# A change to a kernel

A Trainium2 kernel in raw Bass. Each change is traced through the code before it is run; then its result is given, and at the end why.

## The inputs

From the reference program:

~~~python
kernel_name = 'mk_macaron_d1_jaxref_r4_257eb4'
_drawn_inputs = setup_inputs
def setup_inputs(seed: int=0):
    np.random.seed(seed)
    _w = jnp.asarray
    def _L0_attn_setup():
        import jax, jax.numpy as jnp
        import numpy as np
        MASK_VAL = -1000000000.0
        D_MODEL = 256
        N_HEADS = 16
        key = jax.random.key(seed)
        ks = jax.random.split(key, 7)
        b, n, d = (2, 512, D_MODEL)
        def xavier(k, shape):
            fan_in, fan_out = (shape[1], shape[0])
            lim = float(np.sqrt(6.0 / (fan_in + fan_out)))
            return jax.random.uniform(k, shape, jnp.float32, -lim, lim)
        return {'x': jax.random.normal(ks[0], (b, n, d), jnp.float32), 'Wq': xavier(ks[1], (d, d)), 'bq': jnp.zeros((d,), jnp.float32), 'Wkv': xavier(ks[2], (2 * d, d)), 'bkv': jnp.zeros((2 * d,), jnp.float32), 'Wo': xavier(ks[3], (d, d)), 'bo': jnp.zeros((d,), jnp.float32)}
    _L0_attn_in = _L0_attn_setup()
    def _L0_ffn_setup():
        import jax, jax.numpy as jnp
        import numpy as np
        CAPACITY_FACTOR = 1.25
        key = jax.random.key(seed)
        ks = jax.random.split(key, 6)
        B, S, H, E = (4, 1024, 256, 8)
        scale = 1.0 / np.sqrt(H)
        return {'tokens': jax.random.normal(ks[0], (B, S, H), dtype=jnp.float32), 'gate_w': jax.random.normal(ks[1], (E, H), dtype=jnp.float32) * scale, 'w1': jax.random.normal(ks[2], (E, H, H), dtype=jnp.float32) * scale, 'b1': jax.random.normal(ks[3], (E, H), dtype=jnp.float32) * 0.01, 'w2': jax.random.normal(ks[4], (E, H, H), dtype=jnp.float32) * scale, 'b2': jax.random.normal(ks[5], (E, H), dtype=jnp.float32) * 0.01}
    _L0_ffn_in = _L0_ffn_setup()
    _d = {'L0_attn_x': _L0_attn_in['x'], 'L0_attn_Wq': _L0_attn_in['Wq'], 'L0_attn_bq': _L0_attn_in['bq'], 'L0_attn_Wkv': _L0_attn_in['Wkv'], 'L0_attn_bkv': _L0_attn_in['bkv'], 'L0_attn_Wo': _L0_attn_in['Wo'], 'L0_attn_bo': _L0_attn_in['bo'], 'L0_ffn_gate_w': _L0_ffn_in['gate_w'], 'L0_ffn_w1': _L0_ffn_in['w1'], 'L0_ffn_b1': _L0_ffn_in['b1'], 'L0_ffn_w2': _L0_ffn_in['w2'], 'L0_ffn_b2': _L0_ffn_in['b2']}
    _x0 = _d['L0_attn_x']
    _d['L0_attn_x'] = jax.random.normal(jax.random.fold_in(jax.random.key(seed), 1), (8, 1024, 256), dtype=_x0.dtype)
    del _x0
    return _d
def setup_inputs(seed=0):
    import zlib
    import numpy as np
    out = dict(_drawn_inputs(seed))
    spreads = {'L0_attn_bq': (0.0, 0.8), 'L0_attn_bkv': (0.0, 0.1), 'L0_attn_bo': (0.0, 0.1)}
    factors = {}
    for name, (base, spread) in spreads.items():
        noise = np.random.default_rng([zlib.crc32(name.encode()), seed]).standard_normal(out[name].shape)
        drawn = base * np.exp(spread * noise) if base else spread * noise
        out[name] = jnp.asarray(drawn.astype(out[name].dtype))
    for name, factor in factors.items():
        out[name] = (out[name] * factor).astype(out[name].dtype)
    return out
~~~

## The kernel

This version passes the check below. Parts that the changes do not touch are left out, as marked.

~~~python
import concourse.bass as bass
from concourse import mybir
from contextlib import ExitStack
FP32 = mybir.dt.float32
BF16 = mybir.dt.bfloat16
INT32 = mybir.dt.int32
ALU = mybir.AluOpType
ACT = mybir.ActivationFunctionType
AX = mybir.AxisListType
ADD_REDUCE = bass.bass_isa.ReduceOp.add
B, S, D = 8, 1024, 256
H, HD = 16, 16
HG, NG = 4, 4
P = 128
TB = S // P
NT = B * TB
DC = D // P
CW = 512
CT = CW // P
NCH = B * S // CW
TOP2_EARLY = (B - 1) * TB - CT
LOADS = 4
E = 8
CAP = int(1.25 * B * S / E)
EPS = 1e-5
KROWS = 6 * HD
MPARTS = 3
MROWS = MPARTS * HG
VW = HD + 1
BIG = 3.0e38
NU = 48
NGRP = NU // HG
RUNS = ((0, 3, 0), (3, 2, 1), (5, 1, 2))
STACK_DMAS = 2 * len(RUNS)
PLACE = {
    "v": (5, 9, 18, 21), "otr3": (1, 12), "qk3": (15, 24), "x_norm": (8, 24), "xt": (27, 30, 38, 44),
    "bo": (8, 20, 28, 36), "ont": (1, 10, 20, 30), "wo": (7, 16, 25, 36), "otr0": (13, 33), "qk0": (4, 23),
    "otr1": (0, 9), "qk1": (5, 26), "gate0": (4, 19, 23, 31, 43),
    "otr2": (1, 9), "qk2": (5, 22), "gate1": (4, 18, 26, 31, 37),
    "end": (24, 26, 29, 32, 35), "top2": 17,
    "mtr": (8, 7, 5, 7),
}
PROLOGUE_FIRST, PROLOGUE_STEP = 2, 9
NORM_STEP = 1
NORM_LAG = 9
Q2_LAG, Q3_LAG = 3, 5
MFIN_PARTS = 5
OEV_AT = 0
EARLY = 15
def group_shape(g):
    if g < CT:
        return 0, g, g * P, True
    jb = g - CT
    return 1, jb, max(0, jb - CT) * P, jb >= CT
def max_units():
    full = [(ib, h, 0, CW, False) for ib in range(CT, TB) for h in range(HG)]
    diag = [(ib, h, ib // CT * CW, (ib % CT + 1) * P, True) for ib in range(TB) for h in range(HG)]
    out = []
    for i, f in enumerate(full):
        out += [f, diag[2 * i], diag[2 * i + 1]]
    return out
MAX_UNITS = max_units()
def step_plan(hg, prev, nxt):
    extra = {}
    def put(u, *events):
        extra.setdefault(u, []).extend(events)
    def norm_jobs(kind, c, u):
        for t in range(CT):
            put(u + NORM_STEP * t, ("lnstat", kind, c, t))
            put(u + NORM_LAG + NORM_STEP * t, ("lnnorm", kind, c, t))
        put(u + NORM_STEP * CT - NORM_STEP + 1, ("lnaggr", kind, c))
    def project():
        hq = (hg + NG - 1) % NG
        for c, u in enumerate(PLACE[f"qk{hq}"]):
            put(u, ("use", "qk", hq, c))
            put(u + Q2_LAG, ("q2", hq, c))
            put(u + Q3_LAG, ("q3", hq, c))
    def heads_out():
        hq = (hg + NG - 1) % NG
        for c, u in enumerate(PLACE[f"otr{hq}"]):
            put(u, ("use", "otr", hq, c))
    def gate_jobs(c):
        norm, *units = PLACE[f"gate{c}"]
        norm_jobs("last", c, norm)
        for u, job in zip(units, (("xg", c, 0), ("xg", c, 1), ("lg", c), ("lt", c, "last"))):
            put(u, ("use",) + job)
# ... lines 87 to 110 left out
        for u, job in zip(PLACE["end"], (("otr", 3, 0), ("ont", 0), ("wo", 0, "this"), ("ont", 1),
                                                 ("wo", 1, "this"))):
            put(u, ("use",) + job)
        norm_jobs("this", 0, NU - 1 - NORM_LAG - NORM_STEP * (CT - 1))
        put(PLACE["top2"], ("top2",))
    if hg < NG - 1 or nxt:
        for k in range(MFIN_PARTS):
            put(NU - EARLY + k, ("mfin", k))
        put(NU - EARLY + PLACE["mtr"][hg], ("use", "mtr", 0), ("use", "mtr", 1))
    plan = []
    for g in range(NGRP):
        for h in range(HG):
            plan.append(("st", g, h))
            if h == 0 and not (hg == 0 and not prev and g < 2):
                plan.append(("pv", (g - 2) % NGRP))
# ... lines 126 to 133 left out
def batch_plan(prev, nxt):
    return [e for hg in range(NG) for e in step_plan(hg, prev, nxt)]
def prologue_plan():
    def project(hq, c):
        return [(3, "use", "qk", hq, c), (3, "q2", hq, c), (3, "q3", hq, c)]
    plan = project(0, 0) + project(0, 1) + [(3, "use", "v", j) for j in range(4)]
    halves = [(hq, c) for hq in range(1, NG) for c in range(2)]
    for u in range(NU + EARLY):
        if u == NU:
            plan += [(3, "mfin", k) for k in range(MFIN_PARTS)]
        plan.append((3, "s", 1 + u // NU, u % NU))
        for i, half in enumerate(halves):
            first = PROLOGUE_FIRST + i * PROLOGUE_STEP
            plan += [job for job, at in zip(project(*half), (first, first + 7, first + 9)) if at == u]
        if u == NU + 2:
            plan += [(3, "use", "mtr", 0), (3, "use", "mtr", 1)]
    return plan
def epilogue_plan():
    def use(*a):
        return (0, "use") + a
    def norm(c):
        return ([(0, "lnstat", "last", c, t) for t in range(CT)] + [(0, "lnaggr", "last", c)]
                + [(0, "lnnorm", "last", c, t) for t in range(CT)])
    plan = [(0, "pv", NGRP - 2), (0, "pv", NGRP - 1), (0, "oev", 1), use("xg", 0, 0), use("xg", 0, 1),
            use("otr", 3, 1), use("ont", 2), use("lg", 0), use("wo", 2, "last"), use("ont", 3),
            use("lt", 0, "last"), use("wo", 3, "last"), (0, "out")]
    return plan + norm(1) + [use("xg", 1, 0), use("xg", 1, 1), use("lg", 1), use("lt", 1, "last")]
BATCH = {"last": -1, "this": 0, "next": 1}
def count(plan, kind):
    return sum(e[1] == kind for e in plan)
def make_sections():
    before = {"use": 0, "lnaggr": NCH, "lnnorm": CT * NCH}
    out = []
    for plan, times, b in ((prologue_plan(), 1, -1), (batch_plan(False, True), 1, 0),
                           (batch_plan(True, True), B - 2, 1), (batch_plan(True, False), 1, B - 1),
                           (epilogue_plan(), 1, B)):
        out.append((plan, times, b, dict(before)))
        for k in before:
            before[k] += times * count(plan, k)
    return out, before
SECTIONS, COUNTS_AFTER = make_sections()
def walk(eng, handle):
    for plan, times, b0, start in SECTIONS:
        def events(b):
            seen = dict.fromkeys(start, 0)
            for hg, kind, *a in plan:
                def n(k, more=0):
                    if times == 1:
                        return start[k] + seen[k] + more
                    per = count(plan, k)
                    return b * per + (start[k] + seen[k] + more - per * b0)
                handle(b, n, hg, kind, *a)
                if kind in seen:
                    seen[kind] += 1
# ... lines 188 to 192 left out
def wait(eng, sem, value):
    if not isinstance(value, int) or value > 0:
        eng.wait_ge(sem, value)
def program(nc, x, wqk_t, wv_t, wo_t, bqk, bv, bo, gate_t, w1_t, b1, w2_t, b2, out):
    with ExitStack() as ctx:
        ctx.enter_context(nc.allow_non_contiguous_dma(reason="biases and gate columns"))
        def sb(name, shape, dt=FP32):
            return ctx.enter_context(nc.sbuf_tensor(name, shape, dt))
        def pb(name):
            return ctx.enter_context(nc.psum_tensor(name, [P, CW], FP32))
        def sem(name):
            return ctx.enter_context(nc.semaphore(name))
# ... lines 205 to 226 left out
        q_stack = sb("q_stack", [P, NG, HG, S], BF16)
# ... lines 228 to 230 left out
        o_raw = sb("o_raw", [P, S])
        sum_inv = sb("sum_inv", [P, CT * HG, 1])
        o_tok = sb("o_tok", [P, TB, D])
        o_t = sb("o_t", [P, DC, 2 * P])
        max_diag = sb("max_diag", [P, 2, HG, TB])
        max_full = sb("max_full", [P, 2, HG, CT])
        max_rest = sb("max_rest", [P, HG, TB])
        max_parts = sb("max_parts", [P, MPARTS, HG, TB], BF16)
        row_of_head = sb("row_of_head", [32, HG, 1], BF16)
        lg_t = sb("lg_t", [P, P])
        logits = sb("logits", [P, NT, E])
        rank = sb("rank", [P, 1, E])
        counts = sb("counts", [P, E])
# ... lines 244 to 247 left out
        def gate_tables(wide, narrow):
            return ([w[:, 0:NT * E].rearrange("p (t e) -> p t e", e=E) for w in wide]
                    + [narrow[:, i * NT:(i + 1) * NT].rearrange("p (t e) -> p t e", e=1) for i in range(2)])
# ... lines 251 to 266 left out
        misc = pb("misc")
        misc16 = misc[:, :].bitcast(BF16)
        gate_bank = ((*st_bank, s_bank[0]), (s_bank[1], s_bank[2], o_bank, misc))
        part_dram = nc.dram_tensor("part_dram", [NG, 2, 3, HG * HD, S], BF16, kind="Internal").ap()
# ... lines 271 to 277 left out
        misc_free = sem("misc_free")
# ... lines 279 to 281 left out
        rest_ready = sem("rest_ready")
# ... lines 283 to 288 left out
        sel_done = sem("sel_done")
        pv_done = sem("pv_done")
        o_out = sem("o_out")
        s_full = sem("s_full")
        max_done = sem("max_done")
        mparts_ready = sem("mparts_ready")
        max_rows_set = sem("max_rows_set")
        max_rows_ready = sem("max_rows_ready")
        bo_added = sem("bo_added")
        out_written = sem("out_written")
        counted = sem("counted")
        totalled = sem("totalled")
        flag_ready = sem("flag_ready")
        baton = [sem(f"baton{i}") for i in range(2)]
        moe_weights_in = [sem(f"moe_weights_in{i}") for i in range(2)]
        wait_passed = {name: sem(f"wait_passed_{name}") for name in ("sync", "gpsimd", "vector")}
        WEIGHT_DMAS = 6
        CONSTS = 2
        STACK_IN = 16 * STACK_DMAS
        GATE_TURNS, CHUNK_TURNS, EXPERT_TURNS = 3, 5, 5
        TURNS = CHUNK_TURNS + E * EXPERT_TURNS
        def lin(b, k, c):
            return b * k + c
        def passed(eng, name):
            eng.sem_inc(wait_passed[name], 1)
        def x_tiles(t0, n):
            return x_all[:, bass.ds(t0, n), :]
        def row_out(t, width):
            return misc[:, t * width:(t + 1) * width]
        def vector_stats(t, tile):
            nc.vector.bn_stats(stats[:, t, :], x_tiles(tile, 1)[:, 0, :])
        def vector_aggregate(eng):
            eng.drain()
            for t in range(CT):
                last = nc.vector.bn_aggr(mean_var[:, t, :], stats[:, t, :])
            return last
        def vector_normalise(t, tile, dst=xn):
            return nc.vector.tensor_scalar(dst[:, t, :], x_tiles(tile, 1)[:, 0, :], mean_var[:, t, 0:1],
                                           rstd[:, t:t + 1], ALU.subtract, ALU.mult)
        def pool_rstd(eng, fenced, value):
            nc.gpsimd.tensor_scalar_add(rstd[:, :], mean_var[:, :, 1], EPS).then_inc(fenced, 1)
            eng.wait_ge(fenced, value)
            return nc.gpsimd.tensor_tensor(rstd[:, :], rstd[:, :], neg_half[:, :], ALU.pow)
# ... lines 332 to 338 left out
        def gate_xt_of(chunk, odd):
            if isinstance(chunk, int) and chunk < S // CW:
                return x_t[:, :, chunk * CW:(chunk + 1) * CW]
            return gate_xt[odd]
        def gate_pipeline(eng, stages, body):
            def peeled(i):
                body(i % LOADS, {k: i - k for k in range(stages) if 0 <= i - k < NCH})
            for i in range(LOADS):
                peeled(i)
            with eng.Fori(1, NCH // LOADS) as four:
                for slot in range(LOADS):
                    body(slot, {k: four * LOADS + (slot - k) for k in range(stages)})
            for i in range(NCH, NCH + stages - 1):
                peeled(i)
        moe_rstd_sum = [sem(f"moe_rstd_sum{i}") for i in range(2)]
        def tensor_gate_logits(bank, xt):
            for dc in range(DC):
                for t in range(CT):
                    last = nc.tensor.matmul(bank[32 * t:32 * t + 32, 0:P], w_gate[:, dc, :],
                                            xt[:, dc, t * P:(t + 1) * P], start=dc == 0, stop=dc == DC - 1)
            return last
        def tensor_transpose_tiles(dst, src, t0):
            for dc in range(DC):
                for t in range(2):
                    i = 2 * dc + t
                    last = nc.tensor.transpose(dst[:, i * P:(i + 1) * P],
                                               src[:, t0 + t, dc * P:(dc + 1) * P], ident[:, :])
            return last
        def pair_view(bank):
            return bank[:, :].rearrange("p (c t) -> p c t", c=DC)
        def logits_view(bank):
            return bank[:, 0:P].rearrange("p (t e) -> p t e", t=CT)[:, :, 0:E]
        def moe_value(c, e, turn):
            if e is None:
                return c * TURNS + (GATE_TURNS + turn)
            return c * TURNS + (e * EXPERT_TURNS + (GATE_TURNS + CHUNK_TURNS + turn))
# ... lines 375 to 396 left out
        def _(eng):
# ... lines 398 to 407 left out
            def moe_sync(layer):
                def expert(c, e):
                    eng.wait_ge(baton[layer], moe_value(c, e, 0))
                    passed(eng, "sync")
                    for dst, src in ((w1_e, w1_t[bass.ds(e, 1), :, :].rearrange("e (c p) f -> p (e c) f", p=P)),
                                     (w2_e, w2_t[bass.ds(e, 1), :, :].rearrange("e (c p) f -> p (e c) f", p=P)),
                                     (b1_e, b1[bass.ds(e, 1), :].rearrange("e (c p) -> p (e c)", p=P)),
                                     (b2_e, b2[bass.ds(e, 1), :].partition_broadcast(P))):
                        eng.dma_start(dst, src).then_inc(moe_weights_in[layer], 16)
                moe_experts(eng, layer, None, None, expert)
            def handle(b, n, hg, kind, *a):
                if kind == "q3":
                    hq, c = a
                    m = (4, hq if hg == 0 else hq + NG)
                    eng.wait_ge(part3_ready, lin(b, 2 * m[0], 2 * m[1] + c + 1))
                    passed(eng, "sync")
                    if c == 0:
                        wait(eng, stack_in[hq], lin(b, STACK_IN, 0 if hg == 0 else STACK_IN))
                    for qk in range(2):
                        eng.dma_start(part_dram[hq, qk, :, :, c * CW:(c + 1) * CW].rearrange("k p c -> p k c"),
                                      parts[qk * HG * HD:(qk + 1) * HG * HD, c, :, :]).then_inc(parts_out[c], 16)
                    if c == 1:
                        for half in range(2):
                            eng.wait_ge(parts_out[half], lin(b, 32 * m[0], 32 * m[1] + 32))
                            passed(eng, "sync")
                        wait(eng, pv_done, lin(b, NGRP * m[0], NGRP * (m[1] - 3)))
                        for r, times, part in RUNS:
                            rows = slice(r * HD, (r + times) * HD)
                            eng.dma_start(q_stack[rows, hq, :, :].rearrange("r h c -> r (h c)"),
                                          part_dram[hq, 0, 0:times, :, :].rearrange("k (d h) c -> (k d) (h c)", h=HG))\
                               .then_inc(stack_in[hq], 16)
                            eng.dma_start(k_stack[rows, hq, :, :].rearrange("r h c -> r (h c)"),
                                          part_dram[hq, 1, part, :, :].rearrange("(d h) c -> d (h c)", h=HG)
                                          .partition_broadcast(times)).then_inc(stack_in[hq], 16)
                elif kind == "out":
                    eng.wait_ge(misc_free, n("use", 1))
                    passed(eng, "sync")
                    eng.dma_start(out[bass.ds(b * TB - TB, TB), :, :].rearrange("t p d -> p t d"),
                                  x_tiles(b * TB - TB, TB)).then_inc(out_written, 16)
            moe_sync(0)
            walk(eng, handle)
# ... lines 449 to 456 left out
        def _(eng):
# ... lines 458 to 461 left out
            nc.gpsimd.memset(row_of_head[:, :, :], 0.0)
            nc.gpsimd.memset(qk_scale[:, :], 1.0).then_inc(consts_step, 1)
            eng.wait_ge(consts_step, 1)
            nc.gpsimd.affine_select(out=ident[:, :], in_=ident[:, :], compare_op=ALU.not_equal, fill=1.0,
# ... lines 466 to 469 left out
            for e in range(E):
                nc.gpsimd.memset(rank[:, 0, e:e + 1], float(E - e))
            nc.gpsimd.memset(v_aug[:, :, :, HD:VW], 1.0).then_inc(consts_step, 1)
            eng.wait_ge(consts_step, 2)
            for k in range(MPARTS):
                nc.gpsimd.affine_select(out=row_of_head[:, :, :], in_=row_of_head[:, :, :],
                                        compare_op=ALU.not_equal, fill=1.0, base=-HG * k,
                                        pattern=[[-1, HG], [0, 1]], channel_multiplier=1).then_inc(max_rows_ready, 1)
                eng.wait_ge(max_rows_ready, k + 1)
            nc.gpsimd.tensor_copy(ident16[:, :], ident[:, :]).then_inc(consts_ready, 1)
            with eng.Fori(0, NCH) as c:
                eng.wait_ge(stats_ready, c + 1)
                passed(eng, "gpsimd")
                pool_rstd(eng, rstd_sum, c + 1).then_inc(rstd_ready, 1)
            def moe_pool(layer):
                eng.wait_ge(counted, layer + 1)
                nc.gpsimd.partition_all_reduce(total[:, :], counts[:, :], P, ADD_REDUCE).then_inc(totalled, 1)
                def chunk(c, i, turn):
                    eng.wait_ge(baton[layer], turn(1))
                    passed(eng, "gpsimd")
                    pool_rstd(eng, moe_rstd_sum[layer], i + 1).then_inc(baton[layer], 1)
                moe_experts(eng, layer, None, chunk, lambda c, e: eng.nop())
            def handle(b, n, hg, kind, *a):
                if kind == "st":
                    g, h = a
                    if h == HG - 1 and group_shape(g)[3]:
                        eng.wait_ge(exp_done, lin(b, NU * NG, NU * hg + HG * g + HG))
                        passed(eng, "gpsimd")
                        now = probs[:, g % 2, :, 0:P]
                        nc.gpsimd.affine_select(out=now, in_=now, compare_op=ALU.is_ge, fill=0.0, base=0,
                                                pattern=[[0, HG], [1, P]], channel_multiplier=-1)\
                            .then_inc(sel_done, 1)
                elif kind == "lnaggr":
                    eng.wait_ge(stats_ready, n("lnaggr", 1))
                    passed(eng, "gpsimd")
                    pool_rstd(eng, rstd_sum, n("lnaggr", 1)).then_inc(rstd_ready, 1)
                elif kind == "use" and a[0] == "qk":
                    hq, c = a[1:]
                    m = hq if hg == 0 else hq + NG
                    wait(eng, part3_ready, lin(b, 2 * NG, 2 * m + c))
                    eng.wait_ge(misc_free, n("use", 2))
                    nc.gpsimd.tensor_tensor(rest[:, :], qk32[:, :], parts[:, c, 0, :], ALU.subtract)\
                        .then_inc(rest_ready, 1)
                elif kind == "q3":
                    hq, c = a
                    m = hq if hg == 0 else hq + NG
                    eng.wait_ge(part2_ready, lin(b, 2 * NG, 2 * m + c + 1))
                    nc.gpsimd.tensor_tensor(parts[:, c, 2, :], rest[:, :], parts[:, c, 1, :], ALU.subtract)\
                        .then_inc(part3_ready, 1)
                elif kind == "bo":
                    eng.wait_ge(xn_ready, n("lnnorm"))
                    now = x_tiles(b * TB + 2 * a[0], 2)
                    nc.gpsimd.tensor_tensor(now, now, bo_row[:, :, :].to_broadcast([P, 2, D]), ALU.add)\
                        .then_inc(bo_added, 1)
            eng.wait_ge(rstd_ready, NCH)
            nc.gpsimd.sem_inc(misc_free, 1)
            eng.wait_ge(weights_in, 16 * WEIGHT_DMAS)
            eng.wait_ge(misc_free, 1)
            moe_pool(0)
            walk(eng, handle)
            moe_pool(1)
        @block.scalar
        def _(eng):
# ... lines 533 to 540 left out
            def gate_round(slot, chunk):
                odd = slot % 2
                if 0 in chunk:
                    wait(eng, gate_lg_full, chunk[0] - 1)
                    for j in range(2):
                        eng.wait_ge(gate_xt_full, chunk[0] * 2 + (j + 1))
# ... lines 547 to 564 left out
                def gate():
                    eng.wait_ge(baton[layer], 1)
                    _, work, left, _, _ = tables[layer]
                    nc.scalar.activation(work, left, ACT.Exp).then_inc(baton[layer], 1)
                def chunk(c, i, turn):
                    eng.wait_ge(baton[layer], turn(4))
                    for dc in range(DC):
                        dst = xg_t[:, dc, :] if i is c else x_t[:, dc, c * CW:(c + 1) * CW]
                        last = nc.scalar.activation(dst, st_bank[dc][:, :], ACT.Copy)
                    last.then_inc(baton[layer], 1)
                def expert(c, e):
                    eng.wait_ge(baton[layer], moe_value(c, e, 1))
                    for fc in range(DC):
                        nc.scalar.activation(hidden[:, fc, :], st_bank[fc][:, :], ACT.Identity,
                                             bias=b1_e[:, fc:fc + 1])
                    eng.drain()
                    nc.scalar.activation(hidden_e, hidden, ACT.Exp, scale=-1.0).then_inc(baton[layer], 1)
                moe_experts(eng, layer, gate, chunk, expert)
            def evict(b, n, hg, what, *a):
# ... lines 584 to 591 left out
                elif what == "qk":
                    hq, c = a
                    m = hq if hg == 0 else hq + NG
                    wait(eng, parts_out[c], lin(b, 32 * NG, 32 * m))
                    wait(eng, rest_ready, lin(b, 2 * NG, 2 * m + c))
                    for dst in (qk32[:, :], parts[:, c, 0, :]):
                        last = nc.scalar.activation(dst, misc[:, :], ACT.Identity, bias=qk_bias[:, hq:hq + 1],
                                                    scale=qk_scale[:, :])
                    last.then_inc(misc_free, 1)
                elif what == "xt":
                    c, j = a
                    t0 = c * CW + 2 * j * P
                    nc.scalar.activation(x_t[:, :, t0:t0 + 2 * P], pair_view(misc), ACT.Copy).then_inc(misc_free, 1)
                elif what == "xg":
                    j = a[1]
                    nc.scalar.activation(xg_t[:, :, 2 * j * P:2 * (j + 1) * P], pair_view(misc), ACT.Copy)\
                        .then_inc(misc_free, 1)
                elif what == "lg":
                    nc.scalar.activation(lg_t[:, :], misc[:, 0:P], ACT.Copy).then_inc(misc_free, 1)
                elif what == "lt":
                    nc.scalar.activation(logits[:, bass.ds(b * TB + (a[0] * CT + BATCH[a[1]] * TB), CT), :], logits_view(misc),
                                         ACT.Copy).then_inc(misc_free, 1)
                elif what == "ont":
                    for dc in range(DC):
                        last = nc.scalar.activation(o_t[:, dc, :], misc[:, dc * 2 * P:(dc + 1) * 2 * P],
                                                    ACT.Identity, bias=v_bias[:, dc:dc + 1])
                    last.then_inc(misc_free, 1)
                elif what == "mtr":
                    c, hm = a[0], (hg + 1) % NG
                    rows = slice(KROWS, KROWS + MROWS)
                    nc.scalar.activation(q_stack[rows, hm, :, c * CW:(c + 1) * CW],
                                         misc[rows, :].rearrange("p (o c) -> p o c", o=1)
                                         .to_broadcast([MROWS, HG, CW]), ACT.Copy)\
                        .then_inc(misc_free, 1)
                    eng.drain().then_inc(max_rows_set, 1)
            def handle(b, n, hg, kind, *a):
                if kind == "st":
                    g, h = a
                    u = HG * g + h
                    off = group_shape(g)[2]
                    if h == 0:
                        wait(eng, pv_done, lin(b, NGRP * NG, NGRP * hg + g - 1))
                    eng.wait_ge(st_full, lin(b, NU * NG, NU * hg + u + 1))
                    nc.scalar.activation(probs[:, g % 2, h, 0:CW - off], st_bank[u % 3][:, 0:CW - off], ACT.Exp)\
                        .then_inc(exp_done, 1)
                elif kind == "oev":
                    c = a[0]
                    eng.wait_ge(pv_done, lin(b, NGRP * NG, NGRP * hg + (CT, 0)[c]))
                    nc.scalar.activation(o_raw[:, c * CW:(c + 1) * CW], o_bank[:, :], ACT.Copy).then_inc(o_out, 1)
                elif kind == "use":
                    evict(b, n, hg, *a)
# ... lines 643 to 647 left out
        def _(eng):
            for bank in st_bank + s_bank + [o_bank, misc]:
                nc.vector.memset(bank[:, :], 0.0)
            eng.drain().then_inc(consts_ready, 1)
            def gate_round(slot, chunk):
                odd = slot % 2
# ... lines 654 to 704 left out
            def moe_vector(layer):
# ... lines 706 to 725 left out
                def chunk(c, i, turn):
                    eng.wait_ge(baton[layer], turn(0))
                    for t in range(CT):
                        vector_stats(t, c * CT + t)
                    vector_aggregate(eng).then_inc(baton[layer], 1)
                    eng.wait_ge(baton[layer], turn(2))
                    for t in range(CT):
                        last = vector_normalise(t, c * CT + t)
                    last.then_inc(baton[layer], 1)
                weight = work.rearrange("p t e -> p (t e)")
                def expert(c, e):
# ... lines 737 to 740 left out
                    eng.drain()
                    vec.tensor_tensor(hidden, hidden, hidden_e, ALU.mult).then_inc(baton[layer], 1)
                    eng.wait_ge(baton[layer], moe_value(c, e, 4))
                    for j in range(2):
# ... lines 745 to 753 left out
                    last.then_inc(baton[layer], 1)
                moe_experts(eng, layer, gate, chunk, expert)
            def handle(b, n, hg, kind, *a):
                if kind == "s":
                    ahead, u = a
                    ib, h, j0, width, diag = MAX_UNITS[u]
                    eng.wait_ge(s_full, lin(b, NU * NG, NU * (hg + ahead) + u + 1))
                    if diag:
                        passed(eng, "vector")
                    bank = s_bank[u % 3][:, 0:width]
                    if diag:
                        nc.vector.tensor_tensor_reduce(out=bank, in0=bank, in1=causal[:, CW - width:CW],
                                                       scale=1.0, scalar=-BIG, op0=ALU.add, op1=ALU.max,
                                                       accum_out=max_diag[:, (hg + ahead) % 2, h, ib:ib + 1]).then_inc(max_done, 1)
                    else:
                        nc.vector.tensor_reduce(max_full[:, (hg + ahead) % 2, h, ib - CT:ib - CT + 1], bank, AX.X, ALU.max)\
                            .then_inc(max_done, 1)
                elif kind == "mfin":
                    step = (hg + 1) % 2
                    mx, rest_of = max_diag[:, step, :, :], max_rest[:, :, :]
                    eng.drain()
                    if a[0] == 0:
                        late = max_diag[:, step, :, CT:TB]
                        nc.vector.tensor_tensor(late, late, max_full[:, step, :, :], ALU.max)
                    elif a[0] == 1:
                        nc.vector.tensor_scalar(max_parts[:, 0, :, :], mx, -1.0, None, ALU.mult)
                    elif a[0] == 2:
                        nc.vector.scalar_tensor_tensor(out=rest_of, in0=mx, scalar=-1.0,
                                                       in1=max_parts[:, 0, :, :], op0=ALU.mult, op1=ALU.subtract)
                    elif a[0] == 3:
                        nc.vector.tensor_copy(max_parts[:, 1, :, :], rest_of)
                    else:
                        nc.vector.tensor_tensor(max_parts[:, 2, :, :], rest_of, max_parts[:, 1, :, :],
                                                ALU.subtract).then_inc(mparts_ready, 1)
                elif kind in ("lnstat", "lnnorm"):
                    what, c, t = a
                    tile = lin(b, TB, BATCH[what] * TB + c * CT + t)
                    if kind == "lnstat":
                        if t == 0:
                            eng.drain()
# ... lines 794 to 801 left out
                elif kind == "top2":
                    eng.wait_ge(misc_free, n("use", 1))
                    top2(1, 0, TOP2_EARLY)
                elif kind == "q2":
                    hq, c = a
                    m = hq if hg == 0 else hq + NG
                    eng.wait_ge(rest_ready, lin(b, 2 * NG, 2 * m + c + 1))
                    nc.vector.tensor_copy(parts[:, c, 1, :], rest[:, :]).then_inc(part2_ready, 1)
                elif kind == "use" and a[0] == "otr":
                    hq, c = a[1:]
# ... lines 812 to 838 left out
        def _(eng):
# ... lines 840 to 859 left out
                def chunk(c, i, turn):
                    eng.wait_ge(baton[layer], turn(3))
                    for t in range(CT):
                        for dc in range(DC):
                            last = nc.tensor.transpose(st_bank[dc][:, t * P:(t + 1) * P],
                                                       xn[:, t, dc * P:(dc + 1) * P], ident[:, :])
                    last.then_inc(baton[layer], 1)
# ... lines 867 to 882 left out
            def fill(b, n, hg, what, *a):
# ... lines 884 to 902 left out
                elif what == "otr":
                    hq, c = a
                    own = hq == hg
                    eng.wait_ge(o_out, lin(b, 2 * NG, 2 * (hg + own) + c - 1))
                    for t in range(CT):
                        t0 = c * CW + t * P
# ... lines 909 to 912 left out
                    for t in range(2):
                        for dc in range(DC):
                            last = nc.tensor.matmul(misc[:, t * D:(t + 1) * D], o_t[:, dc, t * P:(t + 1) * P],
                                                    w_o[:, dc, :], start=dc == 0, stop=dc == DC - 1)
                elif what == "mtr":
                    c = a[0]
                    eng.wait_ge(mparts_ready, lin(b, NG, hg + 2))
                    for t in range(CT):
                        last = nc.tensor.matmul(misc[KROWS:KROWS + MROWS, t * P:(t + 1) * P],
                                                max_parts[:, :, :, :].rearrange("p k h t -> p (k h) t")[:, :, c * CT + t],
                                                ident16[:, :], start=True, stop=True)
                last.then_inc(misc_full, 1)
            def handle(b, n, hg, kind, *a):
                if kind == "st":
                    g, h = a
                    qc, jb, off, _ = group_shape(g)
                    u = HG * g + h
                    if u == 0:
                        eng.wait_ge(stack_in[hg], lin(b, STACK_IN, STACK_IN))
                        eng.wait_ge(max_rows_set, lin(b, 2 * NG, 2 * hg + 2))
                    wait(eng, exp_done, lin(b, NU * NG, NU * hg + u - 2))
                    nc.tensor.matmul(st_bank[u % 3][:, 0:CW - off],
                                     k_stack[0:KROWS + MROWS, hg, h, jb * P:(jb + 1) * P],
                                     q_stack[0:KROWS + MROWS, hg, h, qc * CW + off:(qc + 1) * CW],
                                     start=True, stop=True).then_inc(st_full, 1)
                elif kind == "s":
                    ahead, u = a
                    hm = (hg + ahead) % NG
                    ib, h, j0, width, _ = MAX_UNITS[u]
                    if u == 0:
                        eng.wait_ge(stack_in[hm], lin(b, STACK_IN, STACK_IN * (1 + (hg + ahead) // NG)))
                    wait(eng, max_done, lin(b, NU * NG, NU * (hg + ahead) + u - 2))
                    nc.tensor.matmul(s_bank[u % 3][:, 0:width], q_stack[0:KROWS, hm, h, ib * P:(ib + 1) * P],
                                     k_stack[0:KROWS, hm, h, j0:j0 + width], start=True, stop=True)\
                        .then_inc(s_full, 1)
                elif kind == "pv":
                    g = a[0]
                    back = g >= NGRP - 2
                    of = hg - back
                    _, jb, off, diag = group_shape(g)
                    if g == 0:
                        wait(eng, o_out, lin(b, 2 * NG, 2 * hg))
                    if g == CT:
                        eng.wait_ge(o_out, lin(b, 2 * NG, 2 * hg + 1))
                    if hg == 0 and not back and jb % 2 == 0 and diag:
                        eng.wait_ge(misc_free, n("use", 1))
                    if diag:
                        eng.wait_ge(sel_done, lin(b, 8 * NG, 8 * of + (g if g < CT else g - CT) + 1))
                    else:
                        eng.wait_ge(exp_done, lin(b, NU * NG, NU * of + HG * g + HG))
                    for h in range(HG):
                        last = nc.tensor.matmul(o_bank[32 * h:32 * h + VW, off:CW],
                                                v_aug[:, jb, of % NG * HG + h, :],
                                                probs[:, g % 2, h, 0:CW - off], start=g in (0, CT),
                                                stop=g in (CT - 1, NGRP - 1))
                    last.then_inc(pv_done, 1)
                elif kind == "use":
                    fill(b, n, hg, *a)
# ... lines 971 to 975 left out
_OUT_SHAPE = (NT, P, D)
def kernel(L0_attn_x, L0_attn_Wq, L0_attn_bq, L0_attn_Wkv, L0_attn_bkv, L0_attn_Wo, L0_attn_bo,
# ... lines 978 to 981 left out
    def grouped(q, k):
        parts = [p.reshape(p.shape[:-1] + (NG, HG, HD)).swapaxes(-1, -2).reshape(p.shape[:-1] + (NG, HG * HD))
                 for p in (q, k)]
        return np.concatenate(parts, axis=-1)
# ... lines 986 to 1004 left out
    args = [nc.dram_tensor(n, v.shape, mybir.dt.from_np(v.dtype), kind="ExternalInput").ap()
            for n, v in arrays.items()]
    out = nc.dram_tensor("out", _OUT_SHAPE, FP32, kind="ExternalOutput").ap()
# ... lines 1008 to 1011 left out
~~~

## The check

Each version is built for the chip and then run in the instruction-level simulator with its race detector on. The run must end, and the outputs must be finite and agree with the reference within bounds. A version can fail by a data race, a semaphore race, a deadlock, NaN or inf, wrong values, a read of memory that it has not written, or a refusal by the build. The simulator fills memory that was never written with NaN and refuses most reads of bytes that still belong to an earlier tile.

## Change 1, to the kernel above

~~~diff
--- before.py
+++ after.py
@@ -38,15 +38,16 @@
     "otr1": (0, 9), "qk1": (5, 26), "gate0": (4, 19, 23, 31, 43),
     "otr2": (1, 9), "qk2": (5, 22), "gate1": (4, 18, 26, 31, 37),
     "end": (24, 26, 29, 32, 35), "top2": 17,
-    "mtr": (8, 7, 5, 7),
+    "mtr": ((34, 46), (40, 46), (14, 46), (14, 46)),
 }
-PROLOGUE_FIRST, PROLOGUE_STEP = 2, 9
+PROLOGUE_FIRST, PROLOGUE_STEP = 2, 8
 NORM_STEP = 1
 NORM_LAG = 9
 Q2_LAG, Q3_LAG = 3, 5
-MFIN_PARTS = 5
+MFIN_LAG = 4
+MFIN_STEPS = (3, 3)
 OEV_AT = 0
-EARLY = 15
+EARLY = 8
 def group_shape(g):
     if g < CT:
         return 0, g, g * P, True
@@ -55,11 +56,12 @@
 def max_units():
     full = [(ib, h, 0, CW, False) for ib in range(CT, TB) for h in range(HG)]
     diag = [(ib, h, ib // CT * CW, (ib % CT + 1) * P, True) for ib in range(TB) for h in range(HG)]
-    out = []
-    for i, f in enumerate(full):
-        out += [f, diag[2 * i], diag[2 * i + 1]]
+    out = diag[:len(full)]
+    for f, d in zip(full, diag[len(full):]):
+        out += [f, d]
     return out
 MAX_UNITS = max_units()
+CHUNK_UNITS = (CT * HG, NU)
 def step_plan(hg, prev, nxt):
     extra = {}
     def put(u, *events):
@@ -114,9 +116,12 @@
         norm_jobs("this", 0, NU - 1 - NORM_LAG - NORM_STEP * (CT - 1))
         put(PLACE["top2"], ("top2",))
     if hg < NG - 1 or nxt:
-        for k in range(MFIN_PARTS):
-            put(NU - EARLY + k, ("mfin", k))
-        put(NU - EARLY + PLACE["mtr"][hg], ("use", "mtr", 0), ("use", "mtr", 1))
+        put(NU - EARLY + 1, ("mjoin",))
+        for c in range(2):
+            at = PLACE["mtr"][hg][c]
+            put(CHUNK_UNITS[c] - EARLY - 1 + MFIN_LAG, ("mfin", c))
+            put(at, ("use", "mtr", c))
+            put(at + 1, ("mcopy", c))
     plan = []
     for g in range(NGRP):
         for h in range(HG):
@@ -139,14 +144,15 @@
     plan = project(0, 0) + project(0, 1) + [(3, "use", "v", j) for j in range(4)]
     halves = [(hq, c) for hq in range(1, NG) for c in range(2)]
     for u in range(NU + EARLY):
-        if u == NU:
-            plan += [(3, "mfin", k) for k in range(MFIN_PARTS)]
         plan.append((3, "s", 1 + u // NU, u % NU))
         for i, half in enumerate(halves):
             first = PROLOGUE_FIRST + i * PROLOGUE_STEP
-            plan += [job for job, at in zip(project(*half), (first, first + 7, first + 9)) if at == u]
-        if u == NU + 2:
-            plan += [(3, "use", "mtr", 0), (3, "use", "mtr", 1)]
+            plan += [job for job, at in zip(project(*half), (first, first + 5, first + 7)) if at == u]
+        for c in range(2):
+            if u == CHUNK_UNITS[c] + 1:
+                plan += [(3, "mjoin")] * c + [(3, "mfin", c)]
+            if u == CHUNK_UNITS[c] + 4:
+                plan += [(3, "use", "mtr", c), (3, "mcopy", c)]
     return plan
 def epilogue_plan():
     def use(*a):
@@ -234,7 +240,7 @@
         o_t = sb("o_t", [P, DC, 2 * P])
         max_diag = sb("max_diag", [P, 2, HG, TB])
         max_full = sb("max_full", [P, 2, HG, CT])
-        max_rest = sb("max_rest", [P, HG, TB])
+        max_rest = sb("max_rest", [P, HG, CT])
         max_parts = sb("max_parts", [P, MPARTS, HG, TB], BF16)
         row_of_head = sb("row_of_head", [32, HG, 1], BF16)
         lg_t = sb("lg_t", [P, P])
@@ -292,7 +298,9 @@
         s_full = sem("s_full")
         max_done = sem("max_done")
         mparts_ready = sem("mparts_ready")
-        max_rows_set = sem("max_rows_set")
+        max_joined = sem("max_joined")
+        mfin_step = sem("mfin_step")
+        max_rows_set = [sem(f"max_rows_set{i}") for i in range(2)]
         max_rows_ready = sem("max_rows_ready")
         bo_added = sem("bo_added")
         out_written = sem("out_written")
@@ -439,6 +447,14 @@
                             eng.dma_start(k_stack[rows, hq, :, :].rearrange("r h c -> r (h c)"),
                                           part_dram[hq, 1, part, :, :].rearrange("(d h) c -> d (h c)", h=HG)
                                           .partition_broadcast(times)).then_inc(stack_in[hq], 16)
+                elif kind == "mcopy":
+                    c, hm = a[0], (hg + 1) % NG
+                    rows, cols = slice(KROWS, KROWS + MROWS), slice(c * CW, (c + 1) * CW)
+                    eng.wait_ge(misc_free, n("use", 1))
+                    passed(eng, "sync")
+                    eng.dma_start(q_stack[rows, hm, 1:HG, cols],
+                                  q_stack[rows, hm, 0:1, cols].to_broadcast([MROWS, HG - 1, CW]))\
+                       .then_inc(max_rows_set[c], 16)
                 elif kind == "out":
                     eng.wait_ge(misc_free, n("use", 1))
                     passed(eng, "sync")
@@ -473,7 +489,7 @@
             eng.wait_ge(consts_step, 2)
             for k in range(MPARTS):
                 nc.gpsimd.affine_select(out=row_of_head[:, :, :], in_=row_of_head[:, :, :],
-                                        compare_op=ALU.not_equal, fill=1.0, base=-HG * k,
+                                        compare_op=ALU.not_equal, fill=-1.0, base=-HG * k,
                                         pattern=[[-1, HG], [0, 1]], channel_multiplier=1).then_inc(max_rows_ready, 1)
                 eng.wait_ge(max_rows_ready, k + 1)
             nc.gpsimd.tensor_copy(ident16[:, :], ident[:, :]).then_inc(consts_ready, 1)
@@ -516,6 +532,28 @@
                     eng.wait_ge(part2_ready, lin(b, 2 * NG, 2 * m + c + 1))
                     nc.gpsimd.tensor_tensor(parts[:, c, 2, :], rest[:, :], parts[:, c, 1, :], ALU.subtract)\
                         .then_inc(part3_ready, 1)
+                elif kind == "mfin":
+                    c, step = a[0], (hg + 1) % 2
+                    tiles = slice(c * CT, (c + 1) * CT)
+                    mx = max_diag[:, step, :, tiles]
+                    if c == 0:
+                        eng.wait_ge(max_done, lin(b, NU * NG, NU * (hg + 1) + CHUNK_UNITS[c]))
+                    else:
+                        eng.wait_ge(max_joined, lin(b, NG, hg + 2))
+                    passed(eng, "gpsimd")
+                    def fenced(k):
+                        eng.wait_ge(mfin_step, lin(b, sum(MFIN_STEPS) * NG,
+                                                   sum(MFIN_STEPS) * (hg + 1) + c * MFIN_STEPS[0] + k))
+                        passed(eng, "gpsimd")
+                    nc.gpsimd.tensor_copy(max_parts[:, 0, :, tiles], mx).then_inc(mfin_step, 1)
+                    fenced(1)
+                    nc.gpsimd.tensor_tensor(max_rest[:, :, :], mx, max_parts[:, 0, :, tiles], ALU.subtract)\
+                        .then_inc(mfin_step, 1)
+                    fenced(2)
+                    nc.gpsimd.tensor_copy(max_parts[:, 1, :, tiles], max_rest[:, :, :]).then_inc(mfin_step, 1)
+                    fenced(3)
+                    nc.gpsimd.tensor_tensor(max_parts[:, 2, :, tiles], max_rest[:, :, :],
+                                            max_parts[:, 1, :, tiles], ALU.subtract).then_inc(mparts_ready, 1)
                 elif kind == "bo":
                     eng.wait_ge(xn_ready, n("lnnorm"))
                     now = x_tiles(b * TB + 2 * a[0], 2)
@@ -619,11 +657,8 @@
                 elif what == "mtr":
                     c, hm = a[0], (hg + 1) % NG
                     rows = slice(KROWS, KROWS + MROWS)
-                    nc.scalar.activation(q_stack[rows, hm, :, c * CW:(c + 1) * CW],
-                                         misc[rows, :].rearrange("p (o c) -> p o c", o=1)
-                                         .to_broadcast([MROWS, HG, CW]), ACT.Copy)\
+                    nc.scalar.activation(q_stack[rows, hm, 0, c * CW:(c + 1) * CW], misc[rows, :], ACT.Copy)\
                         .then_inc(misc_free, 1)
-                    eng.drain().then_inc(max_rows_set, 1)
             def handle(b, n, hg, kind, *a):
                 if kind == "st":
                     g, h = a
@@ -757,6 +792,8 @@
                 if kind == "s":
                     ahead, u = a
                     ib, h, j0, width, diag = MAX_UNITS[u]
+                    if u == 0:
+                        wait(eng, mparts_ready, lin(b, 2 * NG, 2 * (hg + ahead - 1)))
                     eng.wait_ge(s_full, lin(b, NU * NG, NU * (hg + ahead) + u + 1))
                     if diag:
                         passed(eng, "vector")
@@ -768,23 +805,11 @@
                     else:
                         nc.vector.tensor_reduce(max_full[:, (hg + ahead) % 2, h, ib - CT:ib - CT + 1], bank, AX.X, ALU.max)\
                             .then_inc(max_done, 1)
-                elif kind == "mfin":
+                elif kind == "mjoin":
                     step = (hg + 1) % 2
-                    mx, rest_of = max_diag[:, step, :, :], max_rest[:, :, :]
-                    eng.drain()
-                    if a[0] == 0:
-                        late = max_diag[:, step, :, CT:TB]
-                        nc.vector.tensor_tensor(late, late, max_full[:, step, :, :], ALU.max)
-                    elif a[0] == 1:
-                        nc.vector.tensor_scalar(max_parts[:, 0, :, :], mx, -1.0, None, ALU.mult)
-                    elif a[0] == 2:
-                        nc.vector.scalar_tensor_tensor(out=rest_of, in0=mx, scalar=-1.0,
-                                                       in1=max_parts[:, 0, :, :], op0=ALU.mult, op1=ALU.subtract)
-                    elif a[0] == 3:
-                        nc.vector.tensor_copy(max_parts[:, 1, :, :], rest_of)
-                    else:
-                        nc.vector.tensor_tensor(max_parts[:, 2, :, :], rest_of, max_parts[:, 1, :, :],
-                                                ALU.subtract).then_inc(mparts_ready, 1)
+                    late = max_diag[:, step, :, CT:TB]
+                    eng.drain()
+                    nc.vector.tensor_tensor(late, late, max_full[:, step, :, :], ALU.max).then_inc(max_joined, 1)
                 elif kind in ("lnstat", "lnnorm"):
                     what, c, t = a
                     tile = lin(b, TB, BATCH[what] * TB + c * CT + t)
@@ -916,7 +941,7 @@
                                                     w_o[:, dc, :], start=dc == 0, stop=dc == DC - 1)
                 elif what == "mtr":
                     c = a[0]
-                    eng.wait_ge(mparts_ready, lin(b, NG, hg + 2))
+                    eng.wait_ge(mparts_ready, lin(b, 2 * NG, 2 * (hg + 1) + c + 1))
                     for t in range(CT):
                         last = nc.tensor.matmul(misc[KROWS:KROWS + MROWS, t * P:(t + 1) * P],
                                                 max_parts[:, :, :, :].rearrange("p k h t -> p (k h) t")[:, :, c * CT + t],
@@ -929,7 +954,8 @@
                     u = HG * g + h
                     if u == 0:
                         eng.wait_ge(stack_in[hg], lin(b, STACK_IN, STACK_IN))
-                        eng.wait_ge(max_rows_set, lin(b, 2 * NG, 2 * hg + 2))
+                    if u % CHUNK_UNITS[0] == 0 and u <= CHUNK_UNITS[0]:
+                        eng.wait_ge(max_rows_set[u // CHUNK_UNITS[0]], lin(b, 16 * NG, 16 * (hg + 1)))
                     wait(eng, exp_done, lin(b, NU * NG, NU * hg + u - 2))
                     nc.tensor.matmul(st_bank[u % 3][:, 0:CW - off],
                                      k_stack[0:KROWS + MROWS, hg, h, jb * P:(jb + 1) * P],
~~~

### Trace

1. The diff, hunk by hunk.
- Constants: `PLACE["mtr"]` becomes pairs, `PROLOGUE_STEP` 8, `MFIN_LAG`, `MFIN_STEPS`, `EARLY` 15→8.
- `max_units`: 16 diag units first, then 16 (full, diag) pairs; adds `CHUNK_UNITS = (16, 48)`.
- `step_plan`: `mjoin`, `mfin c`, `use mtr c`, `mcopy c`.
- `prologue_plan`: q2/q3 offsets 5/7, same new events.
- Buffers: `max_rest` to `[P, HG, CT]`.
- Semaphores: `max_joined`, `mfin_step`, two `max_rows_set`.
- sync: a DMA within `q_stack` rows 96..107, heads 0→1..3.
- gpsimd: `fill=-1.0`; the `mfin` split moves here.
- scalar: `mtr` evicts head 0 only, drain removed.
- vector: wait on `mparts_ready` at s unit 0; only `mjoin` is left.
- tensor: new wait values for `mtr` and `st`.

2. Unit order. `full` has 4·4 = 16 entries and `diag` has 32. `diag[:16]` is ib 0..3, all heads. The `zip` gives 16 pairs, so the total is 16+32 = 48 = `NU`. After 16 units, tiles 0..3 are complete. They have no full part, because `full` starts at ib 4. Chunk 0 therefore needs no join.

3. Placement. With an s lead of 8, unit 15 goes with st unit 7 and unit 47 with 39. `mfin 0` is at 16-8-1+4 = 11, `mjoin` at 41, `mfin 1` at 48-8-1+4 = 43. `mtr 0` is at 34, 40, 14 or 14 and `mtr 1` at 46; the copies are one unit later. The lines of `step_plan` that place s are left out; the prologue's `range(NU + EARLY)` matches a lead of `EARLY`. In the prologue: `mfin 0` at 17, `mtr 0` at 20, `mjoin` and `mfin 1` at 49, `mtr 1` at 52, last u = 55. Every event falls inside the range.

4. Prologue projections. The starts are 2, 10, ..., 42, with q3 at +7: 9, ..., 49. Does a second qk overtake q3? The next start is at +8, and gpsimd waits `part3_ready` at `2m + c` first. q2 at +5 follows the use. The last q3 at 49 is below 56. Step 1's s begins at u=48; its `stack_in[1]` DMAs are issued at u=17. No cycle.

5. `max_done` wait of `mfin 0`. Prologue, b=-1, hg=3: -192+48·4+16 = 16. Batch 0, hg 0: 48+16 = 64, which is step 1 unit 15. Batch 3, hg 2: 576+144+16 = 736; 15 steps of 48 are 720, plus 16. All increments come from the in-order vector queue. The read covers `max_diag[:, step, :, 0:4]`, while later vector units of that step write tiles 4..7: disjoint bytes.

6. `max_joined`: prologue -4+5 = 1 after one `mjoin`; batch 0 hg 0 waits for 2. `mjoin` drains, then reads `late` and `max_full`, which vector wrote itself. The Trainium skill's VectorE page says that program order does not make a same-engine read-after-write safe; `eng.drain()` stands between them here.

7. `mfin_step`. Each `mfin` increments it three times and the fourth op increments `mparts_ready`. Prologue c=0 waits 1, 2, 3 and c=1 waits 4, 5, 6. Batch 0 hg 0: 6+1 = 7. Batch 2 hg 3 c=1, k=3: 48+24+3+3 = 78; up to step 12 there are 13 steps of 6 = 78. Each value is the exact running total at that point.

8. Is reuse of `max_rest` between the two `mfin` calls safe? The last op of `mfin 0` reads it, and the second op of `mfin 1` writes it. Between them stands `fenced(1)`, a wait on the first op of `mfin 1`, which follows that read in the gpsimd queue. Each core also works only on its own 16 partitions, as the GPSIMD page states, and every op spans the same partitions. The fences cover the write after read, and the read after write in each chain.

9. `max_parts` reuse against TensorE. `mfin 0` of step s+1 waits for that step's unit 15. Vector waited `s_full` for it, and TensorE issued that matmul after `mtr 0` of step s: st 34, 40 or 14 of the previous step comes before st 7 of the next. The Trainium skill has matmuls completing in program order. `mfin 1` is covered by `max_joined` after unit 47, later than `mtr 1` at 46 of the step before.

10. `max_diag` has two halves. Step s overwrites the half of s-2. Vector waits `mparts_ready` >= 2(s-1). Steps 0..s-2 give 2(s-1) increments, so the value matches. Prologue: -2 and 0, both skipped by `wait`. Batch 0 hg 0, ahead 2: 2, supplied by the prologue. Does this close a cycle? `mfin` of step s-2 ran one plan step earlier (st 43), before s unit 0 at st 40 of the following step. `max_full` is touched by vector only, and a later `mjoin`'s drain lies between its read and its next write.

11. TensorE `mtr` wait: prologue -8+8+c+1 = 1, 2; batch 0 hg 0: 3, 4. `mfin 0` precedes and counts first. With `mtr 0` at 14 and `mfin 0` at 11, gpsimd needs exp of st units up to 11 and max unit 15, both issued before TensorE reaches 14. `mtr 1` at 46 needs `mjoin` at 41 and gpsimd's selection at 43, both earlier in plan order.

12. `misc` turns. `use mtr` still counts as one use each, two per step. The shared `fill` and `evict` gate lines are partly left out. `mcopy` waits `misc_free` >= `n("use", 1)`: the base increment by gpsimd plus all uses so far, so this `mtr` has been evicted. Its increment sits on the activation itself, which writes `q_stack[rows, hm, 0, ...]`; the removed drain is not needed for that.

13. The DMA. Source `[12, 1, 512]` broadcast to `[12, 3, 512]`, destination heads 1..3: same dtype, separate bytes, partitions in dim 0. The DMA page lets a source repeat. The stack DMAs write rows 0..95 only (`RUNS` ends at 6·16 = 96), so nothing overlaps them.

14. `max_rows_set[c]`: can two DMAs in flight mix their 16 increments? For c=0, TensorE waits at u=0 and the next `mtr 0` is at 14 at the earliest; for c=1 it waits at u=16 and the next `mtr 1` is at 46. The next DMA depends on that `mtr` through `misc_free`, so the earlier one has completed. Values: batch 0 hg 0 is 16, one prologue DMA; batch 1 hg 0 is 64+16 = 80, five DMAs. Units 0..15 are g<4, `qc = 0`; from 16, `qc = 1`. Each chunk is waited for before its first read.

15. Write-after-read on `q_stack[96:108, hm]`. Its last readers are st matmuls three steps back; scalar has passed `st_full` waits beyond them, and sync inherits this via `misc_free`. Sync's q3 before it waits `pv_done` 12(m-3): hg 1 has m=4, so 12, all of step 0, finished early in step 1. No stall for ever.

16. Sign. `max_parts` now holds +max in three parts and `row_of_head` holds -1 at p = h + 4k. The product is -max as before. The line that puts `row_of_head` into `k_stack` is left out; the name and shape are unchanged. Rounding is symmetric, so the split keeps its precision.

17. Legality. The gpsimd ops touch SBUF only, with fp32/bf16 mixes that `rest` and `ident16` already use. The scalar output starts at partition 96, 12 rows, matching its input. `max_rest` shrinks; three semaphores more in net.

18. Weighing. No count is off and no byte is left unordered in the printed lines. The riskiest new access is the DMA that replicates the max rows into heads 1..3, closed by `eng.wait_ge(max_rows_set[u // CHUNK_UNITS[0]], lin(b, 16 * NG, 16 * (hg + 1)))`. Next is gpsimd reading accumulator outputs on `max_done` alone. The forecast is a pass, with doubt left for the unseen placement and eviction lines.

Verdict before the run: it passes the check (chance of passing: 84 in 100).

### Result

The version passed the check. It also gave the right result on a Trainium2 chip.

## Why change 1 passed

A near version failed with a data race:

~~~text
RaceCondition: Serialization hazard (Pool instruction with Q7 core 6 reading SBUF partitions 96-111 then Pool instruction with Q7 core 0 reading SBUF partitions 96-111): the earlier instruction is Pool instruction #91 and engine Pool is only synchronized with Pool instructions through #90 when the current instruction issues; two Q7 cores both reading, or both writing, the same 16 SBUF partitions at the same time can corrupt data and hang the Pool engine (seen on trn2 hardware). Make the Pool engine wait for the earlier instruction's completion before it issues the current one.
Earlier instruction:
[cut]
~~~

From that version to this one (the hunks that bear on the fault; 2 others are left out):

~~~diff
--- before.py
+++ after.py
@@ -448,4 +448,12 @@
                                           part_dram[hq, 1, part, :, :].rearrange("(d h) c -> d (h c)", h=HG)
                                           .partition_broadcast(times)).then_inc(stack_in[hq], 16)
+                elif kind == "mcopy":
+                    c, hm = a[0], (hg + 1) % NG
+                    rows, cols = slice(KROWS, KROWS + MROWS), slice(c * CW, (c + 1) * CW)
+                    eng.wait_ge(misc_free, n("use", 1))
+                    passed(eng, "sync")
+                    eng.dma_start(q_stack[rows, hm, 1:HG, cols],
+                                  q_stack[rows, hm, 0:1, cols].to_broadcast([MROWS, HG - 1, CW]))\
+                       .then_inc(max_rows_set[c], 16)
                 elif kind == "out":
                     eng.wait_ge(misc_free, n("use", 1))
@@ -547,12 +555,4 @@
                     nc.gpsimd.tensor_tensor(max_parts[:, 2, :, tiles], max_rest[:, :, :],
                                             max_parts[:, 1, :, tiles], ALU.subtract).then_inc(mparts_ready, 1)
-                elif kind == "mcopy":
-                    c, hm = a[0], (hg + 1) % NG
-                    rows, cols = slice(KROWS, KROWS + MROWS), slice(c * CW, (c + 1) * CW)
-                    eng.wait_ge(misc_free, n("use", 1))
-                    passed(eng, "gpsimd")
-                    nc.gpsimd.tensor_copy(q_stack[rows, hm, 1:HG, cols],
-                                          q_stack[rows, hm, 0:1, cols].to_broadcast([MROWS, HG - 1, CW]))\
-                        .then_inc(max_rows_set, 1)
                 elif kind == "bo":
                     eng.wait_ge(xn_ready, n("lnnorm"))
~~~

The easiest place to break is the new replication of the max rows, whose operands start at partition 96. Here sync issues it: `eng.dma_start(q_stack[rows, hm, 1:HG, cols], ...)`, after `eng.wait_ge(misc_free, n("use", 1))`, so no Q7 core reads or writes those rows.

The near version made the same copy with `nc.gpsimd.tensor_copy(q_stack[rows, hm, 1:HG, cols], ...)`. Cores count from an operand's start partition, so core 0 reads partitions 96-111 there, while a 128-partition Pool op has core 6 on them. The message reports that pair, with Pool synchronized only through #90 and the earlier op being #91. Waiting on `misc_free` proves the eviction, not completion of every earlier Pool op.

The printed part of the message does not name the two operations. Likely the earlier op is the prologue's `rest` subtraction at u=18, before the copy at u=20, if the near version has the same schedule: the condition `u == CHUNK_UNITS[c] + 4` puts the copy there. Nothing in the `mtr` chain waits for that op's `rest_ready`.

The rule on two cores sharing 16 partitions comes from the message; the GPSIMD page covers only stale reads across cores. The new `mfin` operations all start at partition 0, and their chain is fenced by `mfin_step`.

The trace in hindsight. The forecast was right. Steps 12 to 14 decided it: they followed the copy on sync from the `misc_free` wait to the read by TensorE, and the counts 16 and 80 recompute. Step 8 used the core map only for the full-span `mfin` operations, where it holds; no step asked why the copy is not on gpsimd, which is the risk the near version shows. The run settles the doubt in step 18 about the unseen placement and eviction lines, and gpsimd's read of accumulator outputs on `max_done`. Steps 3, 12 and 16 rested partly on left-out lines.

To carry over. When a small copy at a nonzero start partition is placed on Pool, map its cores from that start and check that Pool has waited for the completion of each earlier Pool instruction in which a different core reads the same 16 partitions that a core of the copy reads, or writes the same 16 that one writes. A wait on another engine's semaphore covers only the Pool work in that engine's chain.
